# A change to a kernel

A Trainium2 kernel in Tile. Each change is traced through the code before it is run; then its result is given, and at the end why.

## The inputs

From the reference program:

~~~python
kernel_name = 'mk_adj_resnorm_d4_adj_512_c2cbe0'
~~~

The reference program's inputs, by name, type and shape:

~~~text
x: float32 [128, 128, 512]
adj: float32 [128, 128]
L0_gnn_weight: float32 [512, 512]
L0_gnn_bias: float32 [512]
L1_gnn_W: float32 [512, 512]
L1_gnn_a: float32 [1024, 1]
L1_gnn_beta: float32 [1]
L2_gnn_b: float32 [128]
L3_gnn_w_qkv: float32 [512, 1536]
L3_gnn_w_proj: float32 [512, 512]
L3_gnn_b_proj: float32 [512]
L3_gnn_ln_gamma: float32 [512]
L3_gnn_ln_beta: float32 [512]
~~~

## The kernel

This version passes the check below. Parts that the changes do not touch are left out, as marked.

~~~python
from contextlib import ExitStack
import concourse.bass as bass
import concourse.tile as tile
from concourse import mybir
from concourse._compat import with_exitstack
from concourse.masks import make_identity
F32 = mybir.dt.float32
AF = mybir.ActivationFunctionType
ALU = mybir.AluOpType
AX = mybir.AxisListType
PSUM = bass.MemoryType.PSUM
ENG = mybir.EngineType
P = 128
D = 512
K = D // P
G = 4
FIRST = 2
PAIRS = 6
SOON = (0, 4, 0, 4, 10, 0)
WHOLE = 2
KEPT = 8
ATTENDS = 2
RUN = 6
SECTION = 2
PACE = 0
EAGER = 8
H = 8
HD = D // H
S = 32
Q = P // S
ALPHA = 0.2
EPS = 1e-5
MASKED = -1e30
BUFS = {
    "ps": 8,
    "x": 12, "xr": 2, "yT": 4, "z": 1, "e": 1, "et": 1, "eT": 3, "t": 5, "xT": 1, "v": 4,
    "qkT": 2, "pt": 1,
}
LAST, AHEAD = 14, 4
DIRECT = 12
LATER = -0.1
LANDED = 4.0
MARGIN = 1.0
LAND, ROW_LAND = 2.0, 0.0053
B11, B21, B12, B22, T3, T2, T4 = range(7)
T1 = B12
BLOCKS = 7
A11, A12, A22, S1, S2, S3, S4 = range(7)
class Event:
    def __init__(self, count=1):
        self.left, self.at, self.chains = count, 0.0, []
class Plan:
    def __init__(self):
        self.free, self.requests = {}, []
        self.slots = {name: [0.0] * n for name, n in BUFS.items()}
        self.now = 0.0
    def use(self, engine, work, take=None, late=0.05, urgent=False, follow=False):
        names = take if callable(take) else lambda: (take,) if take else ()
        return engine, work, names, late, 0 if follow else 1 if urgent else 2
    def start(self, chain, rank):
        self.step({"chain": chain, "rank": rank, "ready": self.now}, None)
    def done(self, event, late=0.0):
        event.left -= 1
        event.at = max(event.at, self.now + late)
        if not event.left:
            for r in event.chains:
                r["ready"] = max(r["ready"], event.at)
                self.step(r, None)
    def give(self, slot):
        name, i = slot
        self.slots[name][i] = self.now
    def step(self, r, value):
        for want in iter(lambda: r["chain"].send(value), None):
# ... lines 74 to 83 left out
            r["ready"], value = max(r["ready"], want.at), None
    def at(self, r):
        engine, _, take, _, order = r["want"]
        early = min(MARGIN, r["ready"] / 20) if engine == "PE" and order else 0.0
        t = max(r["ready"] + early, self.free.get(engine, 0.0))
        for name, i in self.pick(take()):
            t = max(t, self.slots[name][i])
        return t
    def pick(self, names):
        picked = []
        for name in names:
            free = self.slots[name]
            picked.append(
                min(((name, i) for i in range(len(free)) if (name, i) not in picked),
                    key=lambda slot: free[slot[1]])
            )
        return picked
# ... lines 101 to 132 left out
):
    nc = tc.nc
    NB = x.shape[0]
    dram = ctx.enter_context(tc.tile_pool(name="dram", bufs=4, space=bass.MemoryType.DRAM))
    const = ctx.enter_context(tc.tile_pool(name="const", bufs=1))
    work = ctx.enter_context(tc.tile_pool(name="work", bufs=1))
    small = ctx.enter_context(tc.tile_pool(name="small", bufs=12))
    ps = ctx.enter_context(tc.tile_pool(name="ps", bufs=1, space=PSUM))
    plan = Plan()
    use, give, done = plan.use, plan.give, plan.done
    def buf(slot, *shape):
        return work.tile([P, *shape], F32, name="{}_{}".format(*slot))
    def bank(slot, *shape):
        p = ps.tile([P, D], F32, name="{}_{}".format(*slot))
        if len(shape) == 1:
            return p[:, : shape[0]]
        return p.rearrange("p (a b) -> p a b", a=shape[0])
    def rows(src, n):
        return bass.AP(tensor=src.tensor, offset=src.offset, ap=[[0, P], [1, n]])
    def mean_rstd(src):
        yield use("DVE", 1.02)
        st = small.tile([P, 6], F32, name="st")
        nc.vector.bn_stats(st, src)
        mv, ve = mean_var(st)
        return mv, (yield from root(ve))
    def mean_var(st):
        mv = small.tile([P, 2], F32, name="mv")
        nc.vector.bn_aggr(mv, st)
        ve = small.tile([P, 1], F32, name="ve")
        nc.vector.tensor_scalar(ve, mv[:, 1:2], EPS, None, op0=ALU.add)
        return mv, ve
    def root(ve, follow=False):
        yield use("POOL", 0.65, late=0.1, urgent=True, follow=follow)
        rstd = small.tile([P, 1], F32, name="rstd")
        nc.gpsimd.tensor_tensor(rstd, ve, neghalf, op=ALU.pow)
        return rstd
    def beside(chain, rank):
        event, result = Event(), []
        def run():
            result.append((yield from chain))
            done(event)
        plan.start(run(), rank)
        return event, result
    def layernorm_act(xb):
        mv, rstd = yield from mean_rstd(xb)
        yield use("DVE", 0.21)
        nmr = small.tile([P, 1], F32, name="nmr")
        nc.vector.tensor_scalar(nmr, mv[:, 0:1], rstd, -1.0, op0=ALU.mult, op1=ALU.mult)
        yield use("ACT", 0.81)
        nc.scalar.activation(xb, xb, AF.Identity, bias=nmr, scale=rstd)
    def layernorm_dve(xb):
        mv, rstd = yield from mean_rstd(xb)
        yield use("DVE", 0.67)
        nc.vector.tensor_scalar(xb, xb, mv[:, 0:1], rstd, op0=ALU.subtract, op1=ALU.mult)
    def layernorm_sums(xb, total):
        yield use("DVE", 0.2, follow=True)
        nm = small.tile([P, 1], F32, name="nm")
        nc.vector.tensor_scalar(nm, total, -1.0 / D, None, op0=ALU.mult)
        b_sq = yield use("ACT", 1.2, "t")
        squares = small.tile([P, 1], F32, name="squares")
# ... lines 193 to 196 left out
        ve = small.tile([P, 1], F32, name="ve")
# ... lines 198 to 200 left out
        nmr = small.tile([P, 1], F32, name="nmr")
        nc.scalar.activation(nmr, nm, AF.Identity, scale=rstd)
        nc.scalar.activation(xb, xb, AF.Identity, bias=nmr, scale=rstd)
    def pool_add(dst, other, event, after=None, work=1.4):
        if after:
            yield after
        yield use("POOL", work)
        nc.gpsimd.tensor_tensor(dst, dst, other, op=ALU.add)
        done(event)
    def product(slot, lhs, rhs):
        p = bank(slot, D)
        for k in range(K):
            nc.tensor.matmul(p, lhs(k), rhs(k), start=(k == 0), stop=(k == K - 1))
        return p
    def mixed(xb, nodes, first=False):
        b0, b1 = yield use("PE", 0.9, lambda: ("ps", "yT"), late=0.2)
        p = bank(b0, K, P)
        for k in range(K):
            nc.tensor.matmul(p[:, k, :], xb[:, k * P : (k + 1) * P], nodes, start=True, stop=True)
        yT = buf(b1, K, P)
# ... lines 221 to 234 left out
        nc.tensor.matmul(p, nodes, xb, start=True, stop=True)
# ... lines 236 to 241 left out
        yT = buf(b1, K, P)
        from_squares(yT, scratch)
        return yT, b1
    def to_squares(xt, bt):
        scratch = dram.tile([P, Q, P], F32, name="x_d", bufs=16)
        yield use("SP", 0.5, late=2.3)
        to_rows(xt, scratch)
        give(bt)
        return scratch
    def from_squares(dst, scratch):
        for a in range(Q):
            nc.sync.dma_start(
                dst[:, :, a * S : (a + 1) * S],
                scratch[a * S : (a + 1) * S].rearrange("r q (k s) -> (r q) k s", k=K),
            )
    def permuted(dst, src):
        for q in range(Q):
            nc.sync.dma_start(
                dst[q::Q], src[q * P : (q + 1) * P].rearrange("(k r) o -> r k o", r=S)
            )
    def to_rows(turned, scratch):
        nc.sync.dma_start(scratch, turned)
    def from_rows(dst, scratch):
        nc.sync.dma_start(dst, scratch.rearrange("(a r) c f -> (r c) a f", a=Q))
    ident = const.tile([P, P], F32, name="ident")
    make_identity(nc, ident)
    neghalf = const.tile([P, 1], F32, name="neghalf")
    nc.gpsimd.memset(neghalf, -0.5)
    eps = const.tile([P, 1], F32, name="eps")
    nc.gpsimd.memset(eps, EPS)
    adj_sb = const.tile([P, P], F32, name="adj_sb")
    adjT = const.tile([P, P], F32, name="adjT")
    adj_cols = const.tile([P, Q, S], F32, name="adj_cols")
    ident_cols = const.tile([P, Q, S], F32, name="ident_cols")
    maskb = const.tile([P, P], F32, name="maskb")
    beta_id = const.tile([P, P], F32, name="beta_id")
    wa_rows = const.tile([P, 2, D], F32, name="wa_rows")
    beta1_sb = const.tile([P, 1], F32, name="beta1_sb")
    b2_sb = const.tile([P, 1], F32, name="b2_sb")
    w0_sb = const.tile([P, K, D], F32, name="w0_sb")
    w1_sb = const.tile([P, K, D], F32, name="w1_sb")
    wqkv_sb = const.tile([P, K, 3 * D], F32, name="wqkv_sb")
    wsum_sb = const.tile([P, 3, 3, 2, D // 2], F32, name="wsum_sb")
    wproj_sb = const.tile([P, K, D], F32, name="wproj_sb")
    bias0_sb = const.tile([P, D], F32, name="bias0_sb")
    bproj_sb = const.tile([P, D], F32, name="bproj_sb")
    gamma_sb = const.tile([P, D], F32, name="gamma_sb")
    beta3_sb = const.tile([P, D], F32, name="beta3_sb")
    xs, x_slot = {}, {}
    w0_nat, w0_slot, w0_left = [], [], [DIRECT]
    loaded = [Event() for _ in range(NB)]
    adj_in, adj_ready, bias0_in, w1_in = (Event() for _ in range(4))
    w0_chunk = [Event() for _ in range(K)]
    scalars_in, w0_in, w3_in, wa_ready, w3_ready = (Event() for _ in range(5))
    queue = [LAND]
    def landing(event, rows_of_2k):
        queue[0] = max(queue[0], plan.now + LAND) + rows_of_2k * ROW_LAND
        done(event, queue[0] - plan.now)
    def load(i, engine="SP", queue=nc.sync):
        x_slot[i] = yield use(engine, 0.5, "x")
        xs[i] = buf(x_slot[i], D)
        queue.dma_start(xs[i], x[i])
        landing(loaded[i], P)
    def matrix(dst, src):
        nc.sync.dma_start(dst, src.rearrange("(k p) o -> p k o", p=P))
    def loads():
        yield use("SP", 0.4)
        nc.sync.dma_start(adj_sb, adj)
        landing(adj_in, P // 4)
        yield from load(0, "ACT", nc.scalar)
        w0_slot.append((yield use("SP", 0.0, "qkT")))
        w0_nat.append(
            buf(w0_slot[0], G, 2 * K, P).rearrange("p b c n -> p (b c n)")[:, : K * D].rearrange(
                "p (k o) -> p k o", k=K
            )
        )
        for k in range(K):
            yield use("SP", 0.4)
            nc.sync.dma_start(w0_nat[0][:, k, :], w0[k * P : (k + 1) * P])
            landing(w0_chunk[k], P)
        yield from load(1)
        yield use("SP", 0.4)
        nc.sync.dma_start(bias0_sb, rows(bias0, D))
        landing(bias0_in, P)
        for i in range(2, 4):
            yield from load(i)
        slot = yield use("SP", 1.0, "pt")
        matrix(w1_sb, w1)
        a_sb = buf(slot, H, P).rearrange("p (s k) f -> p s (k f)", s=2)
        nc.sync.dma_start(a_sb, rows(a, 2 * D).rearrange("p (s f) -> p s f", s=2))
        landing(w1_in, (K + 2) * P)
        plan.start(logit_rows(a_sb, slot), 0)
        for i in range(4, 8):
            yield from load(i)
        yield use("SP", 2.0)
        permuted(w0_sb, w0)
        landing(w0_in, K * P)
        yield use("SP", 1.0)
        nc.sync.dma_start(beta1_sb, rows(beta1, 1))
        nc.sync.dma_start(
            b2_sb, bass.AP(tensor=b2.tensor, offset=b2.offset, ap=[[1, P], [1, 1]])
        )
        landing(scalars_in, 2 * P)
        for i in range(8, 12):
            yield from load(i)
        yield use("SP", 2.5)
        permuted(wqkv_sb, w_qkv)
        matrix(wproj_sb, w_proj)
        for dst, src in ((bproj_sb, b_proj), (gamma_sb, gamma), (beta3_sb, beta3)):
            nc.sync.dma_start(dst, rows(src, D))
        landing(w3_in, (4 * K + 3) * P)
        plan.start(weight_sums(), 0)
        for i in range(12, NB):
            yield from load(i)
    idle = []
    def fill(n):
        for i in range(n):
            nc.tensor.transpose(idle[0][:, i % K, :], ident, ident)
    def adjacency():
        b0 = yield use("PE", 2.0, "ps")
        idle.append(bank(b0, K, P))
        fill(10)
        yield adj_in
        b1 = yield use("PE", 0.3, "ps", late=0.2, urgent=True)
        p = bank(b1, K, P)
        nc.tensor.transpose(p[:, 0, :], adj_sb, ident)
# ... lines 368 to 370 left out
        give(b1)
        done(adj_ready)
        give(b0)
        yield scalars_in
# ... lines 375 to 383 left out
        )
    def weight(section, name):
        half, q = D // 2, section * D
        if name in (S1, S2, S4):
            return wsum_sb[:, section, (S1, S2, S4).index(name)]
        k, o = {A11: (0, 0), A12: (2, 0), S3: (0, half), A22: (2, half)}[name]
        return wqkv_sb[:, k : k + 2, q + o : q + o + half]
    def weight_sums():
        yield w3_in
        yield use("POOL", 6.0)
        nc.gpsimd.tensor_scalar(
            wqkv_sb[:, :, :D], wqkv_sb[:, :, :D], HD**-0.5, None, op0=ALU.mult
        )
        for s in range(3):
            for out, a, b, op in (
                (S1, S3, A22, ALU.add), (S2, S1, A11, ALU.subtract),
                (S3, A11, S3, ALU.subtract), (S4, A12, S2, ALU.subtract),
            ):
                yield use("POOL", 1.4)
                nc.gpsimd.tensor_tensor(weight(s, out), weight(s, a), weight(s, b), op=op)
        done(w3_ready)
    def logit_rows(a_sb, slot):
        yield w1_in
        wa = const.tile([P, K, 2], F32, name="wa")
        for s in range(2):
            for k in range(K):
# ... lines 410 to 414 left out
                give(b_s)
        give(slot)
        for s in range(2):
            b0 = yield use("PE", 0.5, "ps", late=0.2, urgent=True)
            p = bank(b0, K, P)
            for k in range(K):
                nc.tensor.transpose(p[:, k, :], wa[:, k, s : s + 1].to_broadcast([P, P]), ident)
            yield use("DVE", 0.7, urgent=True)
            nc.vector.tensor_copy(wa_rows[:, s, :], p.rearrange("p k f -> p (k f)"))
            give(b0)
        done(wa_ready)
    class Group:
        def __init__(self, first, size):
            self.first, self.size, self.half = first, size, size // 2
            self.s = small.tile([P, G, 2], F32, name="s")
            self.logits = [Event(2) for _ in range(size // 2)]
            self.attention = [Event() for _ in range(size // 2)]
            self.summed, self.qk = Event(), Event(8)
            self.squared = [Event() for _ in range(size)]
            self.valued = [Event(2) for _ in range(2)]
            self.rows, self.attended, self.scored = ([Event() for _ in range(size)] for _ in range(3))
            self.heads, self.o, self.sc, self.scratch = {}, {}, {}, {}
            self.eT, self.xT, self.qkT, self.v, self.slot, self.left = {}, None, None, {}, {}, {}
        def read(self, name, of):
            self.left[name] = self.left.get(name, of) - 1
            if not self.left[name]:
                give(self.slot[name])
    def early(i):
        return i - AHEAD if i >= NB - LAST else i
    sizes = [2] * FIRST + [G] * ((NB - 2 * (FIRST + PAIRS)) // G) + [2] * PAIRS
    firsts = [sum(sizes[:g]) for g in range(len(sizes))]
    group_of = [g for g, size in enumerate(sizes) for _ in range(size)]
    groups = {}
    def soon(g):
        return SOON[g - len(sizes)] if g >= len(sizes) - len(SOON) else 0
    def group(i):
        g = group_of[i]
        if g not in groups:
            first, size = firsts[g], sizes[g]
            gr = groups[g] = Group(first, size)
            rank = first - soon(g)
            for h in range(size // 2):
                plan.start(attention1(gr, h), early(first + 2 * h))
            plan.start(gather(gr), first)
            for s in range(3):
                plan.start(section(gr, s), rank + SECTION + (LATER if s == 2 else s / K))
            plan.start(tiled(gr, None, range(size)), rank)
            for b in range(0, size, ATTENDS):
                bs = tuple(range(b, min(b + ATTENDS, size)))
                for bs in (bs,) if g < len(sizes) - 1 else tuple((b,) for b in bs):
                    plan.start(attend(gr, bs), first)
        return groups[g]
    def attention1(gr, h):
        yield gr.logits[h]
# ... lines 469 to 471 left out
        st = small.tile([P, 2, Q, S // Q], F32, name="s2", bufs=4)
        nc.vector.transpose(
            st.rearrange("p i c u -> p i u c"),
            s[:, 2 * h : 2 * h + 2, 1:2, None].to_broadcast([P, 2, S // Q, Q]),
        )
        row = dram.tile([2 * Q, Q, S // Q], F32, name="s_d")
        yield use("SP", 0.5, late=2.0)
        nc.sync.dma_start(
            row.rearrange("j a u -> a j u"), st[::S].rearrange("p i c u -> p (i c) u")
        )
        bz = yield use("SP", 0.5, "z", late=2.2)
        z = buf(bz, 2, P)
        nc.sync.dma_start(
            z, row.rearrange("j a u -> (j a u)")[None, :].to_broadcast([P, 2 * P]).rearrange(
                "p (i f) -> p i f", i=2
            ),
        )
        be = yield use("DVE", 2.1, "e", urgent=True)
        nc.vector.tensor_tensor(
            z, z, s[:, 2 * h : 2 * h + 2, 0:1].to_broadcast([P, 2, P]), op=ALU.add
        )
        e = buf(be, 2, P)
        nc.vector.scalar_tensor_tensor(e, z, ALPHA, z, op0=ALU.mult, op1=ALU.max)
        give(bz)
        nc.vector.tensor_tensor(
            e, e, adj_cols.rearrange("p c r -> p (c r)")[:, None, :].to_broadcast([P, 2, P]),
            op=ALU.mult,
        )
        nmx = small.tile([P, 2], F32, name="nmx")
        nc.vector.tensor_reduce(nmx, e, axis=AX.X, op=ALU.max, negate=True)
        yield use("ACT", 1.2)
        sums = small.tile([P, 2], F32, name="sums")
        for i in range(2):
# ... lines 505 to 507 left out
            )
        bt = yield use("DVE", 1.5, "et")
        rs = small.tile([P, 2], F32, name="rs")
        nc.vector.reciprocal(rs, sums)
        et = buf(bt, Q, 2, S)
        for i in range(2):
            nc.vector.scalar_tensor_tensor(
                e[:, i, :], e[:, i, :], rs[:, i : i + 1], beta_id, op0=ALU.mult, op1=ALU.add
            )
            nc.vector.transpose(et[:, :, i, :], e[:, i, :].rearrange("p (c r) -> p c r", c=Q))
        give(be)
        scratch = dram.tile([P, Q, 2 * S], F32, name="e_d")
        yield use("SP", 0.5, late=2.0)
        to_rows(et.rearrange("p c i s -> p c (i s)"), scratch)
        give(bt)
        gr.slot[h] = yield use("SP", 0.5, "eT", late=3.8)
        eT = buf(gr.slot[h], Q, 2 * S)
        from_rows(eT, scratch)
        gr.eT[h] = eT.rearrange("p a (i s) -> p i a s", i=2)
        done(gr.attention[h])
    def gather(gr):
        n = gr.half * P
        for b in range(gr.size):
            yield gr.squared[b]
        landed = Event(gr.size)
        for b in range(gr.size):
            got = yield use("SP", 2.0, lambda: () if gr.xT else ("xT",))
            if gr.xT is None:
                gr.slot["xT"] = got
                gr.xT = buf(got, BLOCKS, 2, G // 2 * P)
            j, at = b // gr.half, b % gr.half * P
            from_squares(
                gr.xT[:, 2 * j : 2 * j + 2, :, at : at + P].rearrange("p b k n -> p (b k) n"),
                gr.scratch.pop(b),
            )
            done(landed, LANDED)
        yield landed
        yield w3_ready
        for out, a, b in ((T3, B22, B12), (T1, B12, B11), (T2, B22, T1), (T4, B21, T2)):
            yield use("POOL", 0.1 + 0.65 * gr.half)
            nc.gpsimd.tensor_tensor(
                gr.xT[:, out, :, :n], gr.xT[:, a, :, :n], gr.xT[:, b, :, :n], op=ALU.subtract
            )
        done(gr.summed)
    def section(gr, s):
        yield gr.summed
        half, n = gr.half, gr.half * P
        time = (0.9, 0.9, 0.86)[s] if half == 1 else 1.71
        wide = 2 * n
        def multiply(p, w, block, first=False, final=False):
            w, t = weight(s, w), gr.xT[:, block]
            for j in range(half if s == 2 else 2):
                for k in range(2):
                    if s == 2:
                        to = p[:, j * D // 2 : (j + 1) * D // 2]
                        lhs, rhs = t[:, k, j * P : (j + 1) * P], w[:, k, :]
                    else:
                        to = p[:, j * n : (j + 1) * n]
                        lhs, rhs = w[:, k, j * P : (j + 1) * P], t[:, k, :n]
                    nc.tensor.matmul(
                        to, lhs, rhs, start=first and j == 0 and k == 0,
                        stop=final and k == 1, skip_group_check=True,
                    )
            gr.read("xT", 7 * 3)
        def into(t, i, j):
            if s == 2:
                shape = lambda x: x.rearrange("p (b f) -> p b f", b=half)
                return shape(t), gr.v[j][:, :half, i * D // 2 : (i + 1) * D // 2]
            dst = gr.qkT[:, j * half : (j + 1) * half, s * K + 2 * i : s * K + 2 * i + 2, :]
            return t.rearrange("p (c b n) -> p c b n", c=2, b=half), dst.rearrange(
                "p b c n -> p c b n"
            )
        def finished(j):
            done(gr.valued[j] if s == 2 else gr.qk)
        def pieces(*tiles):
            if s != 1:
                return [tiles]
            return [
                tuple(
                    t[:, c].rearrange("p b (c r) -> p b c r", c=Q) if t is tiles[-1]
                    else t[:, c].rearrange("p b (r c) -> p b c r", c=Q)
                    for t in tiles
                )
                for c in range(2)
            ]
        def kept(p, event, held):
            slot = yield use("ACT", 0.6 if half == 2 else 0.38, "t", urgent=True)
            held += [slot, buf(slot, D)[:, :wide]]
            nc.scalar.copy(held[1], p)
            done(event)
        def keep(p):
            event, held = Event(), []
            plan.start(kept(p, event, held), gr.first)
            return event, held
        def added(p, kept, i, j, event):
            yield kept[0]
            yield use("DVE", (0.69 if half == 2 else 0.42) + (0.15 if s == 1 else 0), urgent=True)
            src, dst = into(p, i, j)
            other, _ = into(kept[1][1], i, j)
            for a, b, c in pieces(src, other, dst):
                nc.vector.tensor_tensor(c, a, b, op=ALU.add)
            give(kept[1][0])
            finished(j)
            done(event)
        def add(p, kept, i, j):
            event = Event()
            plan.start(added(p, kept, i, j, event), gr.first)
            return event
        def release(event, bank):
            yield event
            give(bank)
        extra = {2: ("v", "v")}.get(s, ())
        if s < 2 and gr.qkT is None:
            extra = ("qkT",)
        names = ("ps",) + extra
        got = yield use("PE", time, lambda: names[:1] if s < 2 and gr.qkT else names, late=0.2)
        if not isinstance(got[0], str):
            if s == 2:
                for j in range(2):
                    gr.slot["v", j] = got[1 + j]
                    gr.v[j] = buf(got[1 + j], 2, D)
            else:
                gr.slot["qkT"] = got[1]
                gr.qkT = buf(got[1], G, 2 * K, P)
            got = got[0]
        bx = got
        x = bank(bx, D)[:, :wide]
        multiply(x, A11, B11, True)
        m1 = keep(x)
        bz = yield use("PE", time, "ps", late=0.2)
        z = bank(bz, D)[:, :wide]
        multiply(z, A12, B21, True, True)
        plan.start(release(add(z, m1, 0, 0), bz), gr.first)
        yield m1[0]
        yield use("PE", time, late=0.2)
        multiply(x, S2, T2)
        u2 = keep(x)
        by = yield use("PE", time, "ps", late=0.2)
        y = bank(by, D)[:, :wide]
        multiply(y, S3, T3, True)
        yield u2[0]
        yield use("PE", time, late=0.2)
        multiply(x, S1, T1)
        u4 = keep(x)
        c22 = add(y, u4, 1, 1)
        yield u4[0]
        yield use("PE", time, late=0.2)
        multiply(x, S4, B22, final=True)
        def last(bx):
            yield use("ACT", (0.6 if half == 2 else 0.38) + (0.2 if s == 1 else 0), urgent=True)
            for a, c in pieces(*into(x, 0, 1)):
                nc.scalar.copy(c, a)
            give(bx)
            finished(1)
        plan.start(last(bx), gr.first)
        yield c22
        yield use("PE", time, late=0.2)
        multiply(y, A22, T4, final=True)
        plan.start(release(add(y, u2, 1, 0), by), gr.first)
    def tiled(gr, before, bs):
        yield gr.qk
        waiting = list(range(before.size)) if before else []
        for b in waiting:
            yield before.rows[b]
        now, later = bs[:3], bs[3:]
        slots = yield use(
            "PE", 0.25 + 0.87 * len(now) + (0.15 if waiting else 0),
            lambda: ("ps", "ps") * len(now), late=0.0, urgent=True,
        )
        for b in now:
            score(gr, b, slots[:2])
            slots = slots[2:]
        for n, b in enumerate(now):
            done(gr.scored[b], 0.15 - 0.87 * (len(now) - 1 - n))
        for b in later:
            slots = yield use("PE", 0.87, lambda: ("ps", "ps"), late=0.0, follow=True)
            score(gr, b, slots)
            done(gr.scored[b], 0.15)
        for b in waiting:
            slot = yield use("PE", 0.87, "ps", late=0.0, follow=True)
            attends(before, (b,), [slot])
    def score(gr, b, slots):
        p = [bank(slot, K, P) for slot in slots]
        for c in range(K):
            for j in range(2):
                rws = slice(j * HD, (j + 1) * HD)
                nc.tensor.matmul(
                    p[j][:, c, :], gr.qkT[rws, b, c, :], gr.qkT[rws, b, K + c, :],
                    start=True, stop=True,
                )
        gr.sc[b] = p, slots
    def attend(gr, bs):
        for b in bs:
            yield gr.rows[b]
        slots = yield use(
            "PE", 0.25 + 0.87 * len(bs), lambda: ("ps",) * len(bs), late=0.0, urgent=True
        )
        attends(gr, bs, slots if len(bs) > 1 else [slots])
    def attends(gr, bs, slots):
        for b, slot in zip(bs, slots):
            v, prT = gr.heads.pop(b)
            p = bank(slot, K, P)
            for c in range(K):
                for j in range(2):
                    nc.tensor.matmul(
                        p[j * HD : (j + 1) * HD, c, :],
                        v[:, (2 * c + j) * HD : (2 * c + j + 1) * HD],
                        prT[:, j * K + c], start=True, stop=True,
                    )
            gr.read("qkT", gr.size)
            gr.o[b] = p, slot, v
        for n, b in enumerate(bs):
            done(gr.attended[b], 0.2 - 0.87 * (len(bs) - 1 - n))
    def features(xt, bt, gr, b):
        gr.scratch[b] = yield from to_squares(xt, bt)
        done(gr.squared[b])
    def spill(i, xb, biased, kept, spilled):
        yield biased
        yield use("SP", 0.5, late=2.5)
        nc.sync.dma_start(kept, xb)
        give(x_slot[i])
        done(spilled)
    def fetch(i, kept, spilled, fetched):
        yield spilled
        x_slot[i] = yield use("SP", 0.5, "xr", late=3.0)
        xs[i] = buf(x_slot[i], D)
        nc.sync.dma_start(xs[i], kept)
        done(fetched)
    def batch(i):
        yield loaded[i]
        gr, xb = group(i), xs[i]
        if group_of[i] >= RUN:
            yield groups[group_of[i] - RUN].summed
        paced = Event(0)
        paced.at = (i - EAGER) * PACE
        yield paced
        b = i - gr.first
        h = b // 2
        yield adj_ready
        direct = i < DIRECT
        yT, by = yield from mixed(xb, adjT, i == 0) if direct else mixed_rows(xb, adjT)
        biased = Event()
        plan.start(pool_add(xb, bias0_sb, biased, bias0_in), i)
        yield w0_chunk[1] if direct else w0_in
        bp = yield use("PE", 3.44, "ps", late=0.2)
        w = w0_nat[0] if direct else w0_sb
        p = product(bp, lambda k: yT[:, k, :], lambda k: w[:, k, :])
        w0_left[0] -= direct
        if direct and not w0_left[0]:
            give(w0_slot[0])
        give(by)
        yield biased
        yield use("DVE", 0.69, urgent=True)
        total = small.tile([P, 1], F32, name="total")
# ... lines 762 to 776 left out
        yT, by = yield from mixed(xb, gr.eT[h][:, b % 2])
# ... lines 778 to 785 left out
        nc.vector.scalar_tensor_tensor(xb, p, 0.0, xb, op0=ALU.max, op1=ALU.add)
        give(bp)
        yield use("DVE", 0.8)
        total = small.tile([P, 1], F32, name="total")
# ... lines 790 to 793 left out
        yield from layernorm_sums(xb, total)
        bp = yield use("PE", 0.87, "ps", late=0.2, urgent=True)
        p = bank(bp, D)
        nc.tensor.matmul(p, adjT, xb, start=True, stop=True)
        yield use("DVE", 0.69, urgent=True)
        mx = small.tile([P, 1], F32, name="mx")
        nc.vector.tensor_reduce(mx, p, axis=AX.X, op=ALU.max)
# ... lines 801 to 804 left out
        nc.scalar.activation(xb, xb, AF.Identity, bias=mx)
        yield from layernorm_dve(xb)
        yield i
        bt = yield use("DVE", 0.71, "t")
        xt = buf(bt, Q, P)
        nc.vector.transpose(xt.rearrange("p q f -> p (q f)"), xb)
        plan.start(features(xt, bt, gr, b), i)
        biased = Event()
        plan.start(pool_add(xb, beta3_sb, biased), i)
        fetched = biased
        spilled = Event()
        if i < NB - KEPT:
            kept = dram.tile([P, D], F32, name="x_s", bufs=24)
            plan.start(spill(i, xb, biased, kept, spilled), i)
        yield gr.scored[b]
        sc, slots = gr.sc.pop(b)
        pr = gr.qkT[:, b]
        for j in range(2):
            yield use("DVE", 0.69, urgent=True)
            nc.vector.tensor_tensor(
                pr[:, j * K : (j + 1) * K], sc[j], maskb[:, None, :].to_broadcast([P, K, P]),
                op=ALU.add,
            )
            give(slots[j])
        yield use("DVE", 1.22)
        nmx = small.tile([P, H], F32, name="nmx3")
        nc.vector.tensor_reduce(nmx, pr, axis=AX.X, op=ALU.max, negate=True)
        sums = small.tile([P, H], F32, name="sums3")
        if i >= NB - WHOLE:
            yield use("DVE", 1.25)
            nc.vector.tensor_tensor(
                pr, pr, nmx[:, :, None].to_broadcast([P, H, P]), op=ALU.add
            )
            yield use("ACT", 1.1)
            nc.scalar.activation(pr, pr, AF.Exp)
            yield use("DVE", 1.22)
            nc.vector.tensor_reduce(sums, pr, axis=AX.X, op=ALU.add)
        else:
            for j in range(H):
                yield use("ACT", 0.58)
                nc.scalar.activation(
                    pr[:, j, :], pr[:, j, :], AF.Exp, bias=nmx[:, j : j + 1],
                    accum_out=sums[:, j : j + 1],
                )
        yield use("DVE", 1.5)
        rs = small.tile([P, H], F32, name="rs3")
        nc.vector.reciprocal(rs, sums)
        nc.vector.tensor_tensor(pr, pr, rs[:, :, None].to_broadcast([P, H, P]), op=ALU.mult)
        bt = yield use("DVE", 1.24, "pt")
        pt = buf(bt, Q, H, S)
        nc.vector.transpose(
            pt.rearrange("p c h s -> p h c s"), pr.rearrange("p h (c r) -> p h c r", c=Q)
        )
        scratch = dram.tile([P, Q, H * S], F32, name="p_d", bufs=8)
        yield use("SP", 0.5, late=2.8)
        to_rows(pt.rearrange("p c h s -> p c (h s)"), scratch)
        give(bt)
        yield use("SP", 0.5, late=4.0)
        prT = pr.rearrange("p h n -> p (h n)")
        from_rows(prT.rearrange("p (a f) -> p a f", a=Q), scratch)
        prT = prT.rearrange("p (a h s) -> p h a s", a=Q, h=H)
        j = b // gr.half
        yield gr.valued[j]
        gr.heads[b] = gr.v[j][:, b % gr.half], prT
        done(gr.rows[b])
        yield gr.attended[b]
        if i < NB - KEPT:
            fetched = Event()
            plan.start(fetch(i, kept, spilled, fetched), i)
        p, ba, v = gr.o.pop(b)
        yield use("ACT", 0.6, urgent=True)
        oT = v.rearrange("p (k n) -> p k n", k=K)
        nc.scalar.copy(oT, p)
        give(ba)
        yield from (last if i == NB - 1 else usual)(
            i, oT, v, lambda: gr.read(("v", j), gr.half), fetched
        )
    def add_rows(o, fetched, i):
        yield fetched
        added = Event()
        plan.start(pool_add(xs[i], o, added), i)
        return added
    def usual(i, oT, o, release, fetched):
        bp = yield use("PE", 3.44, "ps", late=0.2)
        p = product(bp, lambda k: oT[:, k, :], lambda k: wproj_sb[:, k, :])
        yield use("DVE", 0.69, urgent=True)
        nc.vector.tensor_tensor(o, p, bproj_sb, op=ALU.add)
        give(bp)
        added = yield from add_rows(o, fetched, i)
        xb = xs[i]
        mv, rstd = yield from mean_rstd(o)
        yield added
        b_t1 = yield use("DVE", 1.9, "t")
        t1 = buf(b_t1, D)
        nc.vector.scalar_tensor_tensor(
            t1, o, mv[:, 0:1], gamma_sb, op0=ALU.subtract, op1=ALU.mult
        )
        total = small.tile([P, 1], F32, name="total")
# ... lines 903 to 911 left out
    def last(i, oT, v, release, biased):
        xb = xs[i]
        halves = [slice(h * D // 2, (h + 1) * D // 2) for h in range(2)]
        st = small.tile([P, 2, 6], F32, name="st2", bufs=1)
        multiplied, added = [Event() for _ in halves], Event(2)
        banks = []
        def multiply():
            for h, columns in enumerate(halves):
                bp = yield use("PE", 1.72, "ps", late=0.0, follow=h > 0)
                p = bank(bp, D // 2)
                for k in range(K):
                    nc.tensor.matmul(
                        p, oT[:, k, :], wproj_sb[:, k, columns], start=(k == 0), stop=(k == K - 1)
                    )
                banks.append((p, bp))
                done(multiplied[h], 0.2)
            release()
        plan.start(multiply(), i)
        bo, o = None, None
        for h, columns in enumerate(halves):
            yield multiplied[h]
            p, bp = banks[h]
            got = yield use("DVE", 0.85, lambda: () if o else ("yT",), late=0.0, follow=True)
            if o is None:
                bo, o = got, buf(got, D)
            nc.vector.tensor_tensor(o[:, columns], p, bproj_sb[:, columns], op=ALU.add)
            nc.vector.bn_stats(st[:, h], o[:, columns])
            give(bp)
            plan.start(pool_add(xb[:, columns], o[:, columns], added, biased, 0.7), i)
        yield use("DVE", 0.35, late=0.0, follow=True)
        mv, ve = mean_var(st)
        rooted, rstd = beside(root(ve, follow=True), i)
        b_t1 = yield use("DVE", 0.76, "t", late=0.0, follow=True)
        t1 = buf(b_t1, D)
        nc.vector.scalar_tensor_tensor(
            t1, o, mv[:, 0:1], gamma_sb, op0=ALU.subtract, op1=ALU.mult
        )
        yield rooted
        yield added
        yield use("DVE", 1.8, late=0.0, follow=True)
        nc.vector.scalar_tensor_tensor(xb, t1, rstd[0], xb, op0=ALU.mult, op1=ALU.add)
        give(b_t1)
        give(bo)
        st = small.tile([P, 6], F32, name="st")
        nc.vector.bn_stats(st, xb)
        mv, ve = mean_var(st)
        rstd = yield from root(ve, follow=True)
        for h in range(2):
            yield use("DVE", 0.3, late=0.0, follow=True)
            nc.vector.tensor_scalar(
                xb[:, halves[h]], xb[:, halves[h]], mv[:, 0:1], rstd,
                op0=ALU.subtract, op1=ALU.mult,
            )
            plan.start(store_half(i, xb, halves[h]), i)
    def store_half(i, xb, columns):
        yield use("SP", 0.5)
        nc.sync.dma_start(out[i, :, columns], xb[:, columns])
# ... lines 969 to 976 left out
_INS = [
# ... lines 978 to 980 left out
def kernel(**inputs):
# ... lines 982 to 986 left out
    for name in _INS:
        arr = np.ascontiguousarray(inputs[name])
        arrays[f"in_{name}"] = arr
        args.append(
            nc.dram_tensor(f"in_{name}", arr.shape, mybir.dt.from_np(arr.dtype), kind="ExternalInput").ap()
        )
    res = nc.dram_tensor("out_0", inputs["x"].shape, F32, kind="ExternalOutput").ap()
# ... lines 994 to 998 left out
~~~

## The check

Each version is built for the chip and then run in the instruction-level simulator with its race detector on. The run must end, and the outputs must be finite and agree with the reference within bounds. A version can fail by a data race, a semaphore race, a deadlock, NaN or inf, wrong values, a read of memory that it has not written, or a refusal by the build. The simulator fills memory that was never written with NaN and refuses most reads of bytes that still belong to an earlier tile. Tile gives a tile its slot at its first write; tiles of one tag take their slots in the order in which the code first writes them, while other ready work may be reordered; a deadlock over slots is found when the kernel is built.

## Change 1, to the kernel above

~~~diff
--- before.py
+++ after.py
@@ -21,7 +21,7 @@
 KEPT = 8
 ATTENDS = 2
 RUN = 6
-SECTION = 2
+SECTION = 12
 PACE = 0
 EAGER = 8
 H = 8
@@ -33,18 +33,18 @@
 MASKED = -1e30
 BUFS = {
     "ps": 8,
-    "x": 12, "xr": 2, "yT": 4, "z": 1, "e": 1, "et": 1, "eT": 3, "t": 5, "xT": 1, "v": 4,
-    "qkT": 2, "pt": 1,
+    "x": 10, "xr": 2, "yT": 4, "z": 1, "e": 1, "et": 1, "eT": 3, "t": 5, "xT": 2, "v": 4,
+    "qk": 4, "pt": 1,
 }
 LAST, AHEAD = 14, 4
 DIRECT = 12
-LATER = -0.1
+LATER = 4
 LANDED = 4.0
 MARGIN = 1.0
 LAND, ROW_LAND = 2.0, 0.0053
-B11, B21, B12, B22, T3, T2, T4 = range(7)
-T1 = B12
-BLOCKS = 7
+B11, B21, B12, B22, T3 = range(5)
+T2, T4, T1 = B11, B21, B12
+BLOCKS = 5
 A11, A12, A22, S1, S2, S3, S4 = range(7)
 class Event:
     def __init__(self, count=1):
@@ -136,7 +136,7 @@
     dram = ctx.enter_context(tc.tile_pool(name="dram", bufs=4, space=bass.MemoryType.DRAM))
     const = ctx.enter_context(tc.tile_pool(name="const", bufs=1))
     work = ctx.enter_context(tc.tile_pool(name="work", bufs=1))
-    small = ctx.enter_context(tc.tile_pool(name="small", bufs=12))
+    small = ctx.enter_context(tc.tile_pool(name="small", bufs=8))
     ps = ctx.enter_context(tc.tile_pool(name="ps", bufs=1, space=PSUM))
     plan = Plan()
     use, give, done = plan.use, plan.give, plan.done
@@ -309,9 +309,9 @@
         nc.sync.dma_start(adj_sb, adj)
         landing(adj_in, P // 4)
         yield from load(0, "ACT", nc.scalar)
-        w0_slot.append((yield use("SP", 0.0, "qkT")))
+        w0_slot.append((yield use("SP", 0.0, "qk")))
         w0_nat.append(
-            buf(w0_slot[0], G, 2 * K, P).rearrange("p b c n -> p (b c n)")[:, : K * D].rearrange(
+            buf(w0_slot[0], 2, 2 * K, P).rearrange("p b c n -> p (b c n)").rearrange(
                 "p (k o) -> p k o", k=K
             )
         )
@@ -342,7 +342,7 @@
             b2_sb, bass.AP(tensor=b2.tensor, offset=b2.offset, ap=[[1, P], [1, 1]])
         )
         landing(scalars_in, 2 * P)
-        for i in range(8, 12):
+        for i in range(8, BUFS["x"]):
             yield from load(i)
         yield use("SP", 2.5)
         permuted(wqkv_sb, w_qkv)
@@ -351,7 +351,7 @@
             nc.sync.dma_start(dst, rows(src, D))
         landing(w3_in, (4 * K + 3) * P)
         plan.start(weight_sums(), 0)
-        for i in range(12, NB):
+        for i in range(BUFS["x"], NB):
             yield from load(i)
     idle = []
     def fill(n):
@@ -429,12 +429,20 @@
             self.s = small.tile([P, G, 2], F32, name="s")
             self.logits = [Event(2) for _ in range(size // 2)]
             self.attention = [Event() for _ in range(size // 2)]
-            self.summed, self.qk = Event(), Event(8)
+            self.landed, self.qk = Event(size), Event(8)
+            self.have = {t: Event() for t in (T1, T2, T3, T4)}
+            self.used = {t: Event(3) for t in (B11, B21)}
             self.squared = [Event() for _ in range(size)]
             self.valued = [Event(2) for _ in range(2)]
             self.rows, self.attended, self.scored = ([Event() for _ in range(size)] for _ in range(3))
             self.heads, self.o, self.sc, self.scratch = {}, {}, {}, {}
-            self.eT, self.xT, self.qkT, self.v, self.slot, self.left = {}, None, None, {}, {}, {}
+            self.eT, self.xT, self.slot, self.left = {}, None, {}, {}
+            self.qkT, self.v = [], []
+        def at(self, tiles, b):
+            return tiles[b // 2][:, b % 2]
+        def pair(self, tiles, j):
+            first = j * self.half
+            return tiles[first // 2][:, first % 2 : first % 2 + self.half]
         def read(self, name, of):
             self.left[name] = self.left.get(name, of) - 1
             if not self.left[name]:
@@ -457,7 +465,9 @@
                 plan.start(attention1(gr, h), early(first + 2 * h))
             plan.start(gather(gr), first)
             for s in range(3):
-                plan.start(section(gr, s), rank + SECTION + (LATER if s == 2 else s / K))
+                plan.start(
+                    section(gr, s, groups.get(g - 1)), rank + SECTION + (LATER if s == 2 else s / K)
+                )
             plan.start(tiled(gr, None, range(size)), rank)
             for b in range(0, size, ATTENDS):
                 bs = tuple(range(b, min(b + ATTENDS, size)))
@@ -479,7 +489,7 @@
         nc.sync.dma_start(
             row.rearrange("j a u -> a j u"), st[::S].rearrange("p i c u -> p (i c) u")
         )
-        bz = yield use("SP", 0.5, "z", late=2.2)
+        bz = yield use("SP", 0.5, "z", late=3.4)
         z = buf(bz, 2, P)
         nc.sync.dma_start(
             z, row.rearrange("j a u -> (j a u)")[None, :].to_broadcast([P, 2 * P]).rearrange(
@@ -517,7 +527,7 @@
             nc.vector.transpose(et[:, :, i, :], e[:, i, :].rearrange("p (c r) -> p c r", c=Q))
         give(be)
         scratch = dram.tile([P, Q, 2 * S], F32, name="e_d")
-        yield use("SP", 0.5, late=2.0)
+        yield use("SP", 0.5, late=2.6)
         to_rows(et.rearrange("p c i s -> p c (i s)"), scratch)
         give(bt)
         gr.slot[h] = yield use("SP", 0.5, "eT", late=3.8)
@@ -529,7 +539,6 @@
         n = gr.half * P
         for b in range(gr.size):
             yield gr.squared[b]
-        landed = Event(gr.size)
         for b in range(gr.size):
             got = yield use("SP", 2.0, lambda: () if gr.xT else ("xT",))
             if gr.xT is None:
@@ -540,17 +549,24 @@
                 gr.xT[:, 2 * j : 2 * j + 2, :, at : at + P].rearrange("p b k n -> p (b k) n"),
                 gr.scratch.pop(b),
             )
-            done(landed, LANDED)
-        yield landed
-        yield w3_ready
-        for out, a, b in ((T3, B22, B12), (T1, B12, B11), (T2, B22, T1), (T4, B21, T2)):
-            yield use("POOL", 0.1 + 0.65 * gr.half)
+            done(gr.landed, LANDED)
+        yield gr.landed
+        for out, a, b, when, t in (
+            (T3, B22, B12, None, T3), (T1, B12, B11, None, T1),
+            (B11, B22, T1, gr.used[B11], T2), (B21, B21, B11, gr.used[B21], T4),
+        ):
+            if when:
+                yield when
+            yield use("POOL", 0.1 + 0.65 * gr.half, urgent=True)
             nc.gpsimd.tensor_tensor(
                 gr.xT[:, out, :, :n], gr.xT[:, a, :, :n], gr.xT[:, b, :, :n], op=ALU.subtract
             )
-        done(gr.summed)
-    def section(gr, s):
-        yield gr.summed
+            done(gr.have[t], 0.1)
+    def section(gr, s, before):
+        yield gr.landed
+        yield w3_ready
+        for event in before.scored if before else ():
+            yield event
         half, n = gr.half, gr.half * P
         time = (0.9, 0.9, 0.86)[s] if half == 1 else 1.71
         wide = 2 * n
@@ -569,11 +585,13 @@
                         stop=final and k == 1, skip_group_check=True,
                     )
             gr.read("xT", 7 * 3)
+            if first and block in gr.used:
+                done(gr.used[block], 0.1)
         def into(t, i, j):
             if s == 2:
                 shape = lambda x: x.rearrange("p (b f) -> p b f", b=half)
-                return shape(t), gr.v[j][:, :half, i * D // 2 : (i + 1) * D // 2]
-            dst = gr.qkT[:, j * half : (j + 1) * half, s * K + 2 * i : s * K + 2 * i + 2, :]
+                return shape(t), gr.pair(gr.v, j)[:, :, i * D // 2 : (i + 1) * D // 2]
+            dst = gr.pair(gr.qkT, j)[:, :, s * K + 2 * i : s * K + 2 * i + 2, :]
             return t.rearrange("p (c b n) -> p c b n", c=2, b=half), dst.rearrange(
                 "p b c n -> p c b n"
             )
@@ -616,19 +634,14 @@
         def release(event, bank):
             yield event
             give(bank)
-        extra = {2: ("v", "v")}.get(s, ())
-        if s < 2 and gr.qkT is None:
-            extra = ("qkT",)
-        names = ("ps",) + extra
-        got = yield use("PE", time, lambda: names[:1] if s < 2 and gr.qkT else names, late=0.2)
-        if not isinstance(got[0], str):
-            if s == 2:
-                for j in range(2):
-                    gr.slot["v", j] = got[1 + j]
-                    gr.v[j] = buf(got[1 + j], 2, D)
-            else:
-                gr.slot["qkT"] = got[1]
-                gr.qkT = buf(got[1], G, 2 * K, P)
+        tiles, name = (gr.v, "v") if s == 2 else (gr.qkT, "qk")
+        got = yield use(
+            "PE", time, lambda: ("ps",) + (() if tiles else (name,) * (gr.size // 2)), late=0.2
+        )
+        if not tiles:
+            for m, slot in enumerate(got[1:]):
+                gr.slot[name, m] = slot
+                tiles.append(buf(slot, 2, D) if s == 2 else buf(slot, 2, 2 * K, P))
             got = got[0]
         bx = got
         x = bank(bx, D)[:, :wide]
@@ -639,13 +652,16 @@
         multiply(z, A12, B21, True, True)
         plan.start(release(add(z, m1, 0, 0), bz), gr.first)
         yield m1[0]
+        yield gr.have[T2]
         yield use("PE", time, late=0.2)
         multiply(x, S2, T2)
         u2 = keep(x)
+        yield gr.have[T3]
         by = yield use("PE", time, "ps", late=0.2)
         y = bank(by, D)[:, :wide]
         multiply(y, S3, T3, True)
         yield u2[0]
+        yield gr.have[T1]
         yield use("PE", time, late=0.2)
         multiply(x, S1, T1)
         u4 = keep(x)
@@ -661,6 +677,7 @@
             finished(1)
         plan.start(last(bx), gr.first)
         yield c22
+        yield gr.have[T4]
         yield use("PE", time, late=0.2)
         multiply(y, A22, T4, final=True)
         plan.start(release(add(y, u2, 1, 0), by), gr.first)
@@ -688,11 +705,12 @@
             attends(before, (b,), [slot])
     def score(gr, b, slots):
         p = [bank(slot, K, P) for slot in slots]
+        qk = gr.at(gr.qkT, b)
         for c in range(K):
             for j in range(2):
                 rws = slice(j * HD, (j + 1) * HD)
                 nc.tensor.matmul(
-                    p[j][:, c, :], gr.qkT[rws, b, c, :], gr.qkT[rws, b, K + c, :],
+                    p[j][:, c, :], qk[rws, c, :], qk[rws, K + c, :],
                     start=True, stop=True,
                 )
         gr.sc[b] = p, slots
@@ -714,7 +732,7 @@
                         v[:, (2 * c + j) * HD : (2 * c + j + 1) * HD],
                         prT[:, j * K + c], start=True, stop=True,
                     )
-            gr.read("qkT", gr.size)
+            gr.read(("qk", b // 2), 2)
             gr.o[b] = p, slot, v
         for n, b in enumerate(bs):
             done(gr.attended[b], 0.2 - 0.87 * (len(bs) - 1 - n))
@@ -723,13 +741,13 @@
         done(gr.squared[b])
     def spill(i, xb, biased, kept, spilled):
         yield biased
-        yield use("SP", 0.5, late=2.5)
+        yield use("SP", 0.5, late=3.5)
         nc.sync.dma_start(kept, xb)
         give(x_slot[i])
         done(spilled)
     def fetch(i, kept, spilled, fetched):
         yield spilled
-        x_slot[i] = yield use("SP", 0.5, "xr", late=3.0)
+        x_slot[i] = yield use("SP", 0.5, "xr", late=4.2)
         xs[i] = buf(x_slot[i], D)
         nc.sync.dma_start(xs[i], kept)
         done(fetched)
@@ -737,7 +755,7 @@
         yield loaded[i]
         gr, xb = group(i), xs[i]
         if group_of[i] >= RUN:
-            yield groups[group_of[i] - RUN].summed
+            yield groups[group_of[i] - RUN].landed
         paced = Event(0)
         paced.at = (i - EAGER) * PACE
         yield paced
@@ -810,7 +828,7 @@
         nc.vector.transpose(xt.rearrange("p q f -> p (q f)"), xb)
         plan.start(features(xt, bt, gr, b), i)
         biased = Event()
-        plan.start(pool_add(xb, beta3_sb, biased), i)
+        plan.start(pool_add(xb, beta3_sb, biased, w3_in), i)
         fetched = biased
         spilled = Event()
         if i < NB - KEPT:
@@ -818,7 +836,7 @@
             plan.start(spill(i, xb, biased, kept, spilled), i)
         yield gr.scored[b]
         sc, slots = gr.sc.pop(b)
-        pr = gr.qkT[:, b]
+        pr = gr.at(gr.qkT, b)
         for j in range(2):
             yield use("DVE", 0.69, urgent=True)
             nc.vector.tensor_tensor(
@@ -856,16 +874,16 @@
             pt.rearrange("p c h s -> p h c s"), pr.rearrange("p h (c r) -> p h c r", c=Q)
         )
         scratch = dram.tile([P, Q, H * S], F32, name="p_d", bufs=8)
-        yield use("SP", 0.5, late=2.8)
+        yield use("SP", 0.5, late=4.0)
         to_rows(pt.rearrange("p c h s -> p c (h s)"), scratch)
         give(bt)
-        yield use("SP", 0.5, late=4.0)
+        yield use("SP", 0.5, late=4.6)
         prT = pr.rearrange("p h n -> p (h n)")
         from_rows(prT.rearrange("p (a f) -> p a f", a=Q), scratch)
         prT = prT.rearrange("p (a h s) -> p h a s", a=Q, h=H)
         j = b // gr.half
         yield gr.valued[j]
-        gr.heads[b] = gr.v[j][:, b % gr.half], prT
+        gr.heads[b] = gr.at(gr.v, b), prT
         done(gr.rows[b])
         yield gr.attended[b]
         if i < NB - KEPT:
@@ -877,7 +895,7 @@
         nc.scalar.copy(oT, p)
         give(ba)
         yield from (last if i == NB - 1 else usual)(
-            i, oT, v, lambda: gr.read(("v", j), gr.half), fetched
+            i, oT, v, lambda: gr.read(("v", b // 2), 2), fetched
         )
     def add_rows(o, fetched, i):
         yield fetched
~~~

### Trace

**1. Hunks in order.**
- Constants: `SECTION` 2→12, `LATER` -0.1→4; tags `x` 12→10, `xT` 1→2; `qkT` (2 slots) becomes `qk` (4).
- Block indices: `T2, T4, T1 = B11, B21, B12`, `BLOCKS` 7→5.
- `small` pool: 12→8 buffers per tag.
- `loads`: `w0_nat` on a `qk` slot; load ranges split at `BUFS["x"]`.
- `Group`: `landed`, `have`, `used`, list-valued `qkT` and `v`, helpers `at` and `pair`.
- `group`: `section` receives the previous group. `late` figures rise for several DMAs.
- `gather`: differences written in place, gated by `used`.
- `section`: waits `landed`, `w3_ready`, `before.scored`, `have[...]`; new tile allocation.
- `score`, `attends`, `batch`: new indexing and release keys; the `beta3_sb` add waits `w3_in`; the `RUN` gate uses `landed`.

Parts of adjacency, attention1, batch, kernel, layernorm_sums, logit_rows, mixed, mixed_rows, run, step and usual are left out and are not guessed at.

**2. SBUF space.** `x` falls by 2×2048 = 4096 bytes. `xT` goes from 7×2×256×4 = 14336 to 2×(5×2×256×4) = 20480, up 6144. `qk` is 4×(2×8×128×4) = 32768, equal to the old 2×16384. `small` shows sixteen default tags, each losing four buffers. At 32 bytes each that is -2048, so the net is exactly 0. Unpadded, the sixteen hold 212 bytes per round, so -848 and a net of +1200.

Unpadded totals: constants about 85.6 KB, work 120832 + 2048 = 122880 bytes, small about 2.8 KB. That is near 211.3 KB in decimal units, under the about 208 KiB that the Trainium skill on SBUF gives as usable. Either reading leaves it fitting.

**3. `w0_nat` shape.** A `qk` tile has 2×8×128 = 2048 elements and `K * D` = 4×512 = 2048. Dropping the slice `[: K * D]` is therefore exact.

**4. In-place differences.** `gather` writes T3 = B22−B12 in block 4, then T1 = B12−B11 over B12. B12 has no other reader: `section` multiplies only B11, B21, B22 and the T blocks. T2 = B22−T1 then goes over B11, and T4 = B21−T2 over B21 (`(B21, B21, B11, ...)`, block 0 holding T2 by then). Values match the old ones.

Is B11 overwritten before a section has read it? `used[B11]` is `Event(3)`, and `if first and block in gr.used` fires on `multiply(x, A11, B11, True)` once per section. `multiply(z, A12, B21, True, True)` does the same for B21. The later uses of blocks 0 and 1, `multiply(x, S2, T2)` and `multiply(y, A22, T4, final=True)`, have `first=False` and do not count again. The T3 multiply has `first=True`, but block 4 is not in `used`. Each count reaches exactly three after the reads are traced, and Tile orders the write after them.

**5. Reads of differences.** `yield gr.have[T2]`, `have[T3]`, `have[T1]` and `have[T4]` each precede their multiply; `done(gr.have[t], 0.1)` follows the write. Keys 4, 2, 0, 1 are distinct. The pool operation reads and writes SBUF only, so GpSimd is legal. `read("xT", 7 * 3)` still sees 21 multiplies, the last ones after T4, so the slot is not given back early.

**6. Weights.** `gather` no longer waits for `w3_ready`. Its subtractions touch only `xT`, and `section` now has `yield w3_ready` before any `weight(...)`. `beta3_sb` is read after `w3_in`, whose `landing` comes after the DMA is written. Closed.

**7. Slot shapes.** For size 2, `half` = 1: one tile, and `pair(tiles, j)` is `tiles[0][:, j:j+1]`. For size 4, `half` = 2: `tiles[j][:, 0:2]`. Into `qkT` the destination is [128, half, 2, 128]; into `v` it is [128, half, 256], with PSUM width 256·half. Shapes agree. Releases use `("qk", b // 2)` and `("v", b // 2)` with count 2, matching `gr.slot[name, m]` and two batches per tile.

On the first of sections 0 and 1, `tiles` is empty, so at least two slots come back and `got[1:]` is a list of slots. On the second only `ps` is requested, giving one slot. The mutable list is shared, so the lambda sees the change.

**8. Can the plan stall?** T2 needs all three sections started; section 2 needs `v`. While waiting, sections 0 and 1 hold one `x` bank each, and `z` is released through `add`. Six banks remain for earlier groups' attends and projections, which free `v`. `before.scored` keeps the next group's sections out until this group's Q and K are done, which already implies its section 2 has started. So this group's section 2 (two banks) can overlap the six that `tiled` requests: eight in all.

At the start, `w0` holds one `qk`, groups 0 and 1 one each, and group 2 waits for two. Batches 10 and 11 free `w0` and need only `x` slots, which spills return without needing `qk`.

**9. `xT` order.** Could groups g+1 and g+2 take both `xT` slots ahead of g? Then g+1's sections would wait for `g.scored` for ever. `loads` is one chain in index order and batches run at rank i (the last 14 at i-4 until `yield i`), so g is normally squared first. Nothing printed forbids the inversion, but it needs two whole groups to overtake one. This stays a small residual.

**10. `small` at 8.** A ninth live tile of a tag would be a slot deadlock if only a later instruction on the same engine, or one that depends on it, frees a slot. `nmx3`, `sums3` and `rs3` live while a batch holds its `qk` half: 4 tiles × 2 = 8 at most. `s` is bounded by ten `x` slots, about five groups. `mv` and `rstd` live across a POOL `root` (urgent), in `usual` also the POOL add, and one or two DVE or ACT operations, far fewer than eight batches at 1 to 2 µs each. Closed for the softmax tags, likely for the others.

**11. DRAM scratch.** `SECTION` = 12 lets front batches run further ahead, raising live `x_d` (16) and `x_s` (24). Two `xT` slots drain `x_d` sooner. Ranks limit the lead to about 12–16 batches, and up to ten of those still hold `x` unspilled. That leaves roughly 16 to 20 live `x_s`.

**12. Forecast.** No certain fault was found. The riskiest new access is T2 over B11, closed by `gr.used[B11]` = `Event(3)` with the `first` test. The remaining danger is a slot deadlock from steps 9 and 10. A pass is expected.

Verdict before the run: it passes the check (chance of passing: 77 in 100).

### Result

The version passed the check.

## Why change 1 passed

A near version read memory that it had not written, or went out of bounds:

~~~text
RuntimeError: Attempt to read data for sbuf tensor beta3_sb_95 (id: 26) accessed memory that's uninitialized
~~~

From that version to this one:

~~~diff
--- before.py
+++ after.py
@@ -343,5 +343,5 @@
         )
         landing(scalars_in, 2 * P)
-        for i in range(8, 12):
+        for i in range(8, BUFS["x"]):
             yield from load(i)
         yield use("SP", 2.5)
@@ -352,5 +352,5 @@
         landing(w3_in, (4 * K + 3) * P)
         plan.start(weight_sums(), 0)
-        for i in range(12, NB):
+        for i in range(BUFS["x"], NB):
             yield from load(i)
     idle = []
@@ -829,5 +829,5 @@
         plan.start(features(xt, bt, gr, b), i)
         biased = Event()
-        plan.start(pool_add(xb, beta3_sb, biased), i)
+        plan.start(pool_add(xb, beta3_sb, biased, w3_in), i)
         fetched = biased
         spilled = Event()
~~~

With `x` at 10 slots, the near version broke the order in which `beta3_sb` is loaded and first read.

`loads` is one chain. In the near version `range(8, 12)` puts `load(10)` and `load(11)` before the `beta3_sb` load. `x` now has 10 slots, so `load(10)` needs one back from `spill`. `spill` starts with `yield biased`, and `biased` comes from `pool_add(xb, beta3_sb, biased)`, which waited for no load. The add was therefore written before the load, which matches the message about `beta3_sb`. Tile cannot order a read after a write that comes later in the code. That rule is inferred from the message and the code.

The passing version stops at `range(8, BUFS["x"])`, so only loads 8 and 9 go first and no returned slot is needed. `range(BUFS["x"], NB)` takes up the rest. `w3_in` makes the add wait until `landing(w3_in, ...)`, which follows the write.

`w3_in` alone, with `range(8, 12)` kept, would likely close a cycle in the plan: `load(10)`, `spill`, `biased`, `w3_in`, `loads` (not run).

The kernel before the change had 12 slots for `range(8, 12)`, so the chain reached the parameters without a returned slot.

On a chip. No chip run of this version is shown, and a pass in the simulator leaves that open.

The trace in hindsight. The forecast was right. Step 6 decided it: "`beta3_sb` is read after `w3_in`, whose `landing` comes after the DMA is written." It closes the read.

The trace only lists the load ranges in step 1 and never links 10 slots, `range(8, 12)` and `spill`. Step 8 notes that spills return `x` slots but not that they now also wait for `w3_in`.

Step 2 is false in "constants about 85.6 KB": the printed tiles sum to 83504 bytes. With 122880 and 2768 bytes the unpadded total is 209152, not "near 211.3 KB". It still fits.

Steps 9 to 11 rested on guesses about lead and on left-out scheduler lines. In step 11 the "roughly 16 to 20 live `x_s`" does not follow from its own figures: a lead of 12–16 batches, some still unspilled, cannot leave more than 16. The pass settles that no slot deadlock over `xT` or `small` arose in this build.

To carry over. When a change cuts a pool's slots, check each load chain that takes more slots than exist before its later loads: whatever returns the slot must not read what the chain has yet to load.
